# A change to a kernel

A Trainium2 kernel in raw Bass. Each change is traced through the code before it is run; then its result is given, and at the end why.

## The kernel

This version passes the check below. Parts that the changes do not touch are left out, as marked.

~~~python
import concourse.bass as bass
from concourse import mybir
from contextlib import ExitStack
P = 128
EPS = 1e-5
DEN_EPS = 1e-6
def build(nc, x, Wq, bq, Wk, bk, Wv, bv, Wo, bo, g1, be1, g2, be2, W1, c1, W2, c2, gf, bef,
          ln_g, ln_b, bn_g, bn_b, bn_mean, bn_var, Wr, br, W_down, b_down, W_up, b_up, out):
    F32 = mybir.dt.float32
    F32R = mybir.dt.float32r
    I32 = mybir.dt.int32
    ALU = mybir.AluOpType
    ACT = mybir.ActivationFunctionType
    AX = mybir.AxisListType
    SEQS, S, D = x.shape
    L = Wq.shape[0]
    F = W1.shape[2]
    FC = F // P
    DH = D // 16
    UNITS = L * SEQS
    TT = S // P
    E, _, HID = W_down.shape
# ... lines 23 to 25 left out
    with ExitStack() as ctx:
        def sb(name, shape, dt=F32):
            return ctx.enter_context(nc.sbuf_tensor(name, shape, dt))
        def ps(name, shape):
            return ctx.enter_context(nc.psum_tensor(name, shape, F32))
        def sem(name):
            return ctx.enter_context(nc.semaphore(name))
# ... lines 33 to 46 left out
        NVEC = R_C1 + FC * L
        ffn_rows = sb("ffn_rows", [8, D])
        ffn_cols = sb("ffn_cols", [P, 8])
        C_LN_G, C_LN_B, C_BN_G, C_BN_B, C_BN_MEAN, C_BN_VAR, C_GF, C_BEF = range(8)
        cols = sb("cols", [P, NVEC])
        NLV = 7 + FC
# ... lines 53 to 81 left out
        bkv1_bc = sb("bkv1_bc", [P, 2 * D])
        bo_be2 = sb("bo_be2", [P, 1])
        c2_be1 = sb("c2_be1", [P, 1])
        bq_f = sb("bq_f", [P, 2])
        cb1 = sb("cb1", [P, 1])
        c1_f = sb("c1_f", [P, FC])
        colb = sb("colb", [P, FC + 2])
        cb2 = sb("cb2", [P, 1])
        kv1 = sb("kv1", [P, TT, 2 * D + 1])
        k_min = sb("k_min", [P, TT, D])
        k_exp = sb("k_exp", [P, TT, D])
        k_phi = sb("k_phi", [P, TT, D])
        q_exp = sb("q_exp", [P, S])
        q_min = sb("q_min", [P, S])
        q_phi = sb("q_phi", [P, S])
        ksum_blk = sb("ksum_blk", [P, P])
        kv_blk = sb("kv_blk", [P, P])
        kvT_blk = sb("kvT_blk", [P, P])
        kvo = sb("kvo", [P, P])
        den = sb("den", [P, S])
        rden = sb("rden", [P, S])
        q_n = sb("q_n", [P, S])
        sq1 = sb("sq1", [P, S])
        sq1_hi = sb("sq1_hi", [P, S], F32R)
        sq1_lo = sb("sq1_lo", [P, S], F32R)
        hc2 = sb("hc2", [P, S])
        sq2 = sb("sq2", [P, S])
        sq2_hi = sb("sq2_hi", [P, S], F32R)
        sq2_lo = sb("sq2_lo", [P, S], F32R)
        lnv1 = sb("lnv1", [P, S])
        lnv2 = sb("lnv2", [P, S])
        rstd1 = sb("rstd1", [P, S])
# ... lines 114 to 118 left out
        hid = sb("hid", [P, FC, S])
        hid_hi = sb("hid_hi", [P, FC, S], F32R)
        hid_lo = sb("hid_lo", [P, FC, S], F32R)
        kv_ps = [ps(f"kv_ps{i}", [P, TT // 2, 2 * D]) for i in range(2)]
        q_ps = ps("q_ps", [P, S])
        small_ps = ps("small_ps", [P, 512])
        KV_KSUM, KVT, KVO = small_ps[:, 0:P + 1], small_ps[:, 2 * P:3 * P], small_ps[:, 3 * P:4 * P]
        BIAS, COLB = small_ps[:, 0:2 * P], small_ps[:, 2 * P:2 * P + 8]
        att_ps = ps("att_ps", [P, S])
        up_ps = [ps(f"up_ps{i}", [P, S]) for i in range(2)]
        down_ps = ps("down_ps", [P, S])
        names = """const_ready vec_in ffn_vec_in row_in cols_ps cols_ready lv_ready ffn_cols_ps ffn_cols_ready
            bn_stats stats ln_x_s r_x_ready r_x_sq v_xn_ready r_xn_ready r_f_ready
            xn xn_ps xn_hi zf zf_ps zf_fm_s bn_ln bn_rstd bn_chain logit_ps logit softmax_e gate_diag
            gate_ps gate_bc_ready routed expert_in e_down e_hid_s e_up gated
            raw_loaded sp_waited att_fold ffn_fold wqkv_split cg2_split wo_ready w1_split ffnw_split
            attb_ps ffnb_ps attb_ready cb1_ready c1_ready cb2_ready
            kvproj qproj kv_biased kmin kexp kexpm1 kphi qmin qexp qexpm1 qphi
            kv_ps ksumblk kvblk kvt_ps kvt_sb kvo_ps kvo_sb den_ps den_sb rden_s qn att_done
            sq1_s sq1hi_s sq1lo_s var1 lnv1_s rstd1_s z1_s z1hi_s z1lo_s
            up gelu hid_hi_s hid_lo_s down hc2_s sq2_s sq2hi_s sq2lo_s var2 lnv2_s rstd2_s z2_s z2hi_s state x_state
            fin_fold cbf_ps cbf_ready fin_h fin_sq_s fin_var fin_ln_s fin_rstd_s fin_z fin_y fin_out_ps
            fin_gated y_ready out_sent""".split()
        s = {n: sem(n) for n in names}
        def load_layer(sp, l):
            sp.dma_start(raw_att[:, 0, :], Wq[l]).then_inc(s["raw_loaded"], 16)
            sp.dma_start(raw_att[:, 1, :], Wk[l]).then_inc(s["raw_loaded"], 16)
            sp.dma_start(raw_att[:, 2, :], Wv[l]).then_inc(s["raw_loaded"], 16)
            sp.dma_start(raw_att[:, 3, :], Wo[l]).then_inc(s["raw_loaded"], 16)
            sp.dma_start(raw_bkv[0:1, 0:D], bk[l:l + 1, :] if isinstance(l, int) else bk[bass.ds(l, 1), :]).then_inc(s["raw_loaded"], 16)
            sp.dma_start(raw_bkv[0:1, D:2 * D], bv[l:l + 1, :] if isinstance(l, int) else bv[bass.ds(l, 1), :]).then_inc(s["raw_loaded"], 16)
            sp.dma_start(raw_w1[:, :], W1[l]).then_inc(s["raw_loaded"], 16)
            sp.dma_start(raw_w2[:, :, :], W2[l].rearrange("(j p) n -> p j n", p=P)).then_inc(s["raw_loaded"], 16)
        LOADS = 8 * 16
        ATT_STEPS, FFN_STEPS = 7, 7
# ... lines 154 to 175 left out
        def dve_split_wqkv(dve, l, wait_free):
            dve.wait_ge(s["att_fold"], l * ATT_STEPS + 6)
            if wait_free:
                dve.wait_ge(s["qproj"], l * SEQS)
                dve.wait_ge(s["kvproj"], l * SEQS * 2)
            nc.vector.tensor_copy(wqkv_hi[:, :], fold_att[:, :]).then_inc(s["wqkv_split"], 1)
            dve.wait_ge(s["wqkv_split"], l * 2 + 1)
            nc.vector.tensor_tensor(wqkv_lo[:, :], fold_att[:, :], wqkv_hi[:, :].bitcast(F32),
                                    ALU.subtract).then_inc(s["wqkv_split"], 1)
        def dve_split_cg2(dve, l, wait_free):
            dve.wait_ge(s["att_fold"], l * ATT_STEPS + 7)
            if wait_free:
                dve.wait_ge(s["att_done"], l * SEQS)
            nc.vector.tensor_copy(cg2_hi[:, :], fold_cg2[:, :]).then_inc(s["cg2_split"], 1)
            dve.wait_ge(s["cg2_split"], l * 2 + 1)
            nc.vector.tensor_tensor(cg2_lo[:, :], fold_cg2[:, :], cg2_hi[:, :].bitcast(F32),
                                    ALU.subtract).then_inc(s["cg2_split"], 1)
        def dve_fold_wo(dve, l, wait_free):
            dve.wait_ge(s["att_fold"], l * ATT_STEPS + 4)
            if wait_free:
                dve.wait_ge(s["kvo_ps"], l * SEQS)
            nc.vector.tensor_scalar(wo_c[:, :], raw_att[:, 3, :], wo_sum[:, :], None,
                                    ALU.subtract).then_inc(s["wo_ready"], 1)
        def dve_fold_att_biases(dve, l, wait_free):
            dve.wait_ge(s["attb_ps"], l + 1)
            dve.wait_ge(s["ffnb_ps"], l + 1)
            if wait_free:
                dve.wait_ge(s["cb1_ready"], l)
                dve.wait_ge(s["cb2_ready"], l)
                dve.wait_ge(s["c1_ready"], l)
                dve.wait_ge(s["qphi"], l * SEQS)
                dve.wait_ge(s["kv_biased"], l * SEQS * 2)
            nc.vector.tensor_scalar(bkv1_bc[:, 0:D], BIAS[:, 0:D], 1.0, None, ALU.add).then_inc(s["attb_ready"], 1)
# ... lines 209 to 214 left out
        def dve_fold_ffn_first(dve, l, wait_free):
# ... lines 216 to 234 left out
            nc.vector.tensor_tensor(w2_c[:, :, :], raw_w2[:, :, :],
                                    w2_sum[:, :].unsqueeze(2).to_broadcast([P, FC, D]),
                                    ALU.subtract).then_inc(s["ffn_fold"], 1)
        def dve_split_w1(dve, l, wait_free):
            dve.wait_ge(s["ffn_fold"], l * FFN_STEPS + 5)
            if wait_free:
                dve.wait_ge(s["up"], l * SEQS * FC)
            nc.vector.tensor_copy(w1_hi[:, :], fold_w1[:, :]).then_inc(s["w1_split"], 1)
            dve.wait_ge(s["w1_split"], l * 2 + 1)
            nc.vector.tensor_tensor(w1_lo[:, :], fold_w1[:, :], w1_hi[:, :].bitcast(F32),
                                    ALU.subtract).then_inc(s["w1_split"], 1)
        def dve_split_ffn(dve, l, wait_free):
            dve.wait_ge(s["ffn_fold"], l * FFN_STEPS + 7)
            if wait_free:
                dve.wait_ge(s["down"], l * SEQS)
            nc.vector.tensor_copy(cg1_hi[:, :], fold_cg1[:, :]).then_inc(s["ffnw_split"], 1)
            nc.vector.tensor_copy(w2_hi[:, :, :], w2_c[:, :, :]).then_inc(s["ffnw_split"], 1)
            dve.wait_ge(s["ffnw_split"], l * 4 + 1)
            nc.vector.tensor_tensor(cg1_lo[:, :], fold_cg1[:, :], cg1_hi[:, :].bitcast(F32),
                                    ALU.subtract).then_inc(s["ffnw_split"], 1)
            dve.wait_ge(s["ffnw_split"], l * 4 + 2)
            nc.vector.tensor_tensor(w2_lo[:, :, :], w2_c[:, :, :], w2_hi[:, :, :].bitcast(F32),
                                    ALU.subtract).then_inc(s["ffnw_split"], 1)
        def dve_fold_c1(dve, l, wait_free):
            dve.wait_ge(s["attb_ready"], l * 5 + 5)
            if wait_free:
                dve.wait_ge(s["gelu"], l * SEQS * FC)
            nc.vector.tensor_tensor(c1_f[:, :], colb[:, 1:1 + FC], lv_f[:, V_C1:V_C1 + FC],
                                    ALU.add).then_inc(s["c1_ready"], 1)
        def dve_fold_cb2(dve, l, wait_free):
            if wait_free:
                dve.wait_ge(s["hc2_s"], l * SEQS)
            nc.vector.tensor_copy(cb2[:, :], colb[:, 1 + FC:2 + FC]).then_inc(s["cb2_ready"], 1)
        def pe_fold_biases(pe, l, wait_free):
            pe.wait_ge(s["raw_loaded"], l * LOADS + LOADS)
            pe.wait_ge(s["att_fold"], l * ATT_STEPS + 5)
            if wait_free:
                pe.wait_ge(s["kvo_sb"], l * SEQS - 1)
            nc.tensor.matmul(COLB[:, 0:1], raw_att[:, 0, :], lv_a[:, V_BE2P:V_BE2P + 1], start=True, stop=True)
            nc.tensor.matmul(COLB[:, 1:2], centre[:, :], bo_be2[:, :], start=True, stop=True)
# ... lines 275 to 296 left out
        r_f = sb("r_f", [P, SEQS * TT])
        fin_zb = sb("fin_zb", [P, 2, S])
        xn_tm = fin_zb[:, :, :]
        zf_tm = hid[:, 0:2, :]
        zf_fm = gate_tm[:, :, :, :].rearrange("p b s d -> p b (s d)")
        zf_sum = sb("zf_sum", [P, SEQS])
        bn_v = sb("bn_v", [P, 2])
        z_bn = sb("z_bn", [P, SEQS])
        lg = sb("lg", [SEQS, E])
        lg_e = sb("lg_e", [SEQS, E])
        r_cols = sb("r_cols", [SEQS, 6])
        gate_d = sb("gate_d", [SEQS, SEQS])
        gate_bc = sb("gate_bc", [P, SEQS])
        CONSTS = 14
        cbf = sb("cbf", [P, 1])
        fin_sq = sb("fin_sq", [P, 2, S])
        fin_ln = sb("fin_ln", [P, S])
        fin_rstd = sb("fin_rstd", [P, 2, S])
        STATS_GROUPS = [(i, i + 2) for i in range(0, SEQS, 2)]
        def dve_stats(dve, g):
            b0, b1 = STATS_GROUPS[g]
            for b in range(b0, b1):
                if b % 2 == 0:
                    dve.wait_ge(x_in[b // 2], 16)
                for t in range(TT):
                    nc.vector.bn_stats(st[:, b * TT + t, :], x_tm[:, b, t, :]).then_inc(s["bn_stats"], 1)
            for i in range(b0 * TT, b1 * TT):
                dve.wait_ge(s["bn_stats"], i + 1)
                nc.vector.bn_aggr(mv[:, i, :], st[:, i, :]).then_inc(s["stats"], 1)
        def dve_stats_of_xn(dve, g):
            i0, i1 = STATS_GROUPS[g][0] * TT, STATS_GROUPS[g][1] * TT
            dve.wait_ge(s["r_x_ready"], g + 1)
            nc.vector.tensor_tensor(v_xn[:, i0:i1], r_x[:, i0:i1], r_x[:, i0:i1], ALU.mult).then_inc(s["r_x_sq"], 1)
            dve.wait_ge(s["r_x_sq"], g + 1)
            nc.vector.tensor_tensor(v_xn[:, i0:i1], v_xn[:, i0:i1], mv[:, i0:i1, 1], ALU.mult).then_inc(s["v_xn_ready"], 1)
        def dve_r_f(dve, g):
            i0, i1 = STATS_GROUPS[g][0] * TT, STATS_GROUPS[g][1] * TT
            dve.wait_ge(s["r_xn_ready"], g + 1)
            nc.vector.tensor_tensor(r_f[:, i0:i1], r_xn[:, i0:i1], r_x[:, i0:i1], ALU.mult).then_inc(s["r_f_ready"], 1)
        def act_rstd_x(act, g):
            i0, i1 = STATS_GROUPS[g][0] * TT, STATS_GROUPS[g][1] * TT
            act.wait_ge(s["stats"], i1)
            nc.scalar.activation(ln_x[:, i0:i1], mv[:, i0:i1, 1], ACT.Ln, bias=eps_col[:, :]).then_inc(s["ln_x_s"], 1)
            act.wait_ge(s["ln_x_s"], 2 * g + 1)
            nc.scalar.activation(r_x[:, i0:i1], ln_x[:, i0:i1], ACT.Exp, scale=-0.5).then_inc(s["r_x_ready"], 1)
            act.wait_ge(s["v_xn_ready"], g + 1)
            nc.scalar.activation(ln_x[:, i0:i1], v_xn[:, i0:i1], ACT.Ln, bias=eps_col[:, :]).then_inc(s["ln_x_s"], 1)
            act.wait_ge(s["ln_x_s"], 2 * g + 2)
            nc.scalar.activation(r_xn[:, i0:i1], ln_x[:, i0:i1], ACT.Exp, scale=-0.5).then_inc(s["r_xn_ready"], 1)
        LATE_XN = range(4, SEQS)
        def dve_xn(dve, b):
            if b >= 2:
                dve.wait_ge(s["xn_ps"], b - 1)
            for t in range(TT):
                i = b * TT + t
                nc.vector.tensor_scalar(xn_tm[:, b % 2, t * D:(t + 1) * D], x_tm[:, b, t, :], mv[:, i, 0:1],
                                        r_x[:, i:i + 1], ALU.subtract, ALU.mult).then_inc(s["xn"], 1)
        def xn_bank(b):
            return att_ps if b in LATE_XN else up_ps[0]
        def pe_xn_transpose(pe, b):
            pe.wait_ge(s["xn"], TT * (b + 1))
            if b in LATE_XN:
                pe.wait_ge(s["z1_s"], b - 3)
            elif b >= 1:
                pe.wait_ge(s["x_state"], b)
            for t in range(TT):
                last = nc.tensor.transpose(xn_bank(b)[:, t * P:(t + 1) * P], xn_tm[:, b % 2, t * D:(t + 1) * D], ident[:, :])
            last.then_inc(s["xn_ps"], 1)
        def act_xn_hi(act, b):
            act.wait_ge(s["xn_ps"], b + 1)
            nc.scalar.activation(z_hi[:, b, :], xn_bank(b)[:, :], ACT.Identity).then_inc(s["xn_hi"], 1)
        def dve_xn_lo(dve, b):
            dve.wait_ge(s["xn_hi"], b + 1)
            nc.vector.tensor_tensor(z_lo[:, b, :], xn_bank(b)[:, :], z_hi[:, b, :].bitcast(F32),
                                    ALU.subtract).then_inc(s["x_state"], 1)
        def dve_zf(dve, b):
            dve.wait_ge(s["r_f_ready"], b // 2 + 1)
            if b >= 2:
                dve.wait_ge(s["zf_ps"], b - 1)
            for t in range(TT):
                i = b * TT + t
                nc.vector.tensor_scalar(zf_tm[:, b % 2, t * D:(t + 1) * D], x_tm[:, b, t, :], mv[:, i, 0:1],
                                        r_f[:, i:i + 1], ALU.subtract, ALU.mult).then_inc(s["zf"], 1)
        def zf_bank(b):
            return up_ps[0] if b in (5, 7) else down_ps
        def pe_zf_transpose(pe, b):
            pe.wait_ge(s["zf"], TT * (b + 1))
            if b >= 1:
                pe.wait_ge(s["zf_fm_s"], b if b < 5 else b - 1)
            for t in range(TT):
                last = nc.tensor.transpose(zf_bank(b)[:, t * P:(t + 1) * P], zf_tm[:, b % 2, t * D:(t + 1) * D], ident[:, :])
            last.then_inc(s["zf_ps"], 1)
        def act_zf_fm(act, b):
            act.wait_ge(s["zf_ps"], b + 1)
            if b == 0:
                act.wait_ge(s["ffn_cols_ready"], 1)
            nc.scalar.activation(zf_fm[:, b, :], zf_bank(b)[:, :], ACT.Identity,
                                 scale=ffn_cols[:, C_LN_G:C_LN_G + 1], bias=ffn_cols[:, C_LN_B:C_LN_B + 1],
                                 accum_out=zf_sum[:, b:b + 1]).then_inc(s["zf_fm_s"], 1)
        def pe_cols(pe):
            pe.wait_ge(s["const_ready"], CONSTS)
            pe.wait_ge(s["vec_in"], 8 * 16)
            nc.tensor.transpose(small_ps[:, 0:NVEC], vec_rows[0:NVEC, :], ident[0:NVEC, 0:NVEC]).then_inc(s["cols_ps"], 1)
        def pe_ffn_cols(pe):
            pe.wait_ge(s["ffn_vec_in"], 8 * 16)
            nc.tensor.transpose(att_ps[:, 0:8], ffn_rows[:, :], ident[0:8, 0:8]).then_inc(s["ffn_cols_ps"], 1)
# ... lines 403 to 417 left out
        def act_bn_rstd(act):
            act.wait_ge(s["ffn_cols_ready"], 1)
            nc.scalar.activation(bn_v[:, 0:1], ffn_cols[:, C_BN_VAR:C_BN_VAR + 1], ACT.Ln, bias=eps_col[:, :]).then_inc(s["bn_ln"], 1)
            act.wait_ge(s["bn_ln"], 1)
            nc.scalar.activation(bn_v[:, 1:2], bn_v[:, 0:1], ACT.Exp, scale=-0.5).then_inc(s["bn_rstd"], 1)
        def dve_batch_norm(dve):
            ch = s["bn_chain"]
            dve.wait_ge(s["zf_fm_s"], SEQS)
            dve.wait_ge(s["bn_rstd"], 1)
            nc.vector.tensor_scalar(z_bn[:, :], zf_sum[:, :], 1.0 / S, None, ALU.mult).then_inc(ch, 1)
            dve.wait_ge(ch, 1)
            nc.vector.tensor_scalar(z_bn[:, :], z_bn[:, :], ffn_cols[:, C_BN_MEAN:C_BN_MEAN + 1], bn_v[:, 1:2],
                                    ALU.subtract, ALU.mult).then_inc(ch, 1)
            dve.wait_ge(ch, 2)
            nc.vector.tensor_scalar(z_bn[:, :], z_bn[:, :], ffn_cols[:, C_BN_G:C_BN_G + 1],
                                    ffn_cols[:, C_BN_B:C_BN_B + 1], ALU.mult, ALU.add).then_inc(ch, 1)
        def pe_logits(pe):
            pe.wait_ge(s["bn_chain"], 3)
            pe.wait_ge(s["row_in"], 32)
            nc.tensor.matmul(down_ps[0:SEQS, 0:E], z_bn[:, :], wr_sb[:, :], start=True, stop=True).then_inc(s["logit_ps"], 1)
        def act_softmax(act):
            act.wait_ge(s["logit"], 3)
            nc.scalar.activation(lg_e[:, :], lg[:, :], ACT.Exp, bias=r_cols[:, 0:1],
                                 accum_out=r_cols[:, 1:2]).then_inc(s["softmax_e"], 1)
        def pe_gate_bc(pe):
            pe.wait_ge(s["gate_diag"], 1)
            nc.tensor.matmul(down_ps[:, 0:SEQS], ones[0:SEQS, :], gate_d[:, :], start=True, stop=True).then_inc(s["gate_ps"], 1)
        def dve_route(dve):
            lgs = s["logit"]
            dve.wait_ge(s["logit_ps"], 1)
            nc.vector.tensor_tensor(lg[:, :], down_ps[0:SEQS, 0:E], br_bc[:, :], ALU.add).then_inc(lgs, 1)
            dve.wait_ge(lgs, 1)
            nc.vector.reduce_max(r_cols[:, 2:3], lg[:, :], AX.X).then_inc(lgs, 1)
            dve.wait_ge(lgs, 2)
            nc.vector.tensor_scalar(r_cols[:, 0:1], r_cols[:, 2:3], -1.0, None, ALU.mult).then_inc(lgs, 1)
            dve.wait_ge(s["softmax_e"], 1)
            nc.vector.reciprocal(r_cols[:, 3:4], r_cols[:, 1:2]).then_inc(lgs, 1)
            dve.wait_ge(lgs, 4)
            nc.vector.tensor_scalar(lg_e[:, :], lg_e[:, :], r_cols[:, 3:4], None, ALU.mult).then_inc(lgs, 1)
            dve.wait_ge(lgs, 5)
            nc.vector.reduce_max(r_cols[:, 4:5], lg_e[:, :], AX.X).then_inc(lgs, 1)
            dve.wait_ge(lgs, 6)
            nc.vector.tensor_scalar(gate_d[:, :], ident[0:SEQS, 0:SEQS], r_cols[:, 4:5], None, ALU.mult).then_inc(s["gate_diag"], 1)
            nc.vector.tensor_scalar(lg[:, :], lg_e[:, :], r_cols[:, 4:5], None, ALU.is_equal).then_inc(lgs, 1)
            dve.wait_ge(lgs, 7)
            nc.vector.tensor_tensor(lg[:, :], lg[:, :], expert_m8[:, :], ALU.mult).then_inc(lgs, 1)
            dve.wait_ge(lgs, 8)
            nc.vector.tensor_reduce(r_cols[:, 5:6], lg[:, :], AX.X, ALU.min).then_inc(lgs, 1)
            dve.wait_ge(lgs, 9)
            nc.vector.tensor_scalar(expert_i[:, :], r_cols[:, 5:6], float(E), None, ALU.add).then_inc(s["routed"], 1)
            dve.wait_ge(s["gate_ps"], 1)
            nc.vector.tensor_copy(gate_bc[:, :], down_ps[:, 0:SEQS]).then_inc(s["gate_bc_ready"], 1)
        def pe_expert_down(pe, b):
            if b == 0:
                pe.wait_ge(s["expert_in"], SEQS * 64)
            if b >= 2:
                pe.wait_ge(s["e_hid_s"], b - 1)
            if b == 1:
                pe.wait_ge(s["cbf_ready"], 1)
            bank = small_ps if b % 2 else q_ps
            nc.tensor.matmul(bank[0:HID, :], ew_down[:, b, :], zf_fm[:, b, :], start=True, stop=True).then_inc(s["e_down"], 1)
        def dve_expert_relu(dve, b):
            dve.wait_ge(s["e_down"], b + 1)
            if b >= 2:
                dve.wait_ge(s["e_up"], b - 1)
            bank = small_ps if b % 2 else q_ps
            nc.vector.tensor_scalar(e_hid[0:HID, b % 2, :], bank[0:HID, :], eb_down[:, b:b + 1], 0.0,
                                    ALU.add, ALU.max).then_inc(s["e_hid_s"], 1)
        def pe_expert_up(pe, b):
            pe.wait_ge(s["e_hid_s"], b + 1)
            if b >= 2:
                pe.wait_ge(s["gated"], b - 1)
            for t in range(TT):
                last = nc.tensor.matmul(kv_ps[b % 2][:, t // 2, (t % 2) * D:(t % 2 + 1) * D],
                                        e_hid[:, b % 2, t * P:(t + 1) * P], ew_up[:, b, :], start=True, stop=True)
            last.then_inc(s["e_up"], 1)
        def act_expert_silu(act, b):
            act.wait_ge(s["e_up"], b + 1)
            if b == 0:
                act.wait_ge(s["gate_bc_ready"], 1)
            nc.scalar.activation(gate_tm[:, b, :, :], kv_ps[b % 2][:, :, :], ACT.Silu,
                                 scale=gate_bc[:, b:b + 1]).then_inc(s["gated"], 1)
        def dve_final_fold_1(dve):
            dve.wait_ge(s["cg2_split"], L * 2)
            nc.vector.tensor_scalar(fold_cg2[:, :], centre[:, :], layer_vecs[:, L, V_G2P:V_G2P + 1], None,
                                    ALU.mult).then_inc(s["fin_fold"], 1)
            dve.wait_ge(s["att_done"], UNITS)
            dve.wait_ge(s["fin_fold"], 1)
            nc.vector.tensor_copy(cg2_hi[:, :], fold_cg2[:, :]).then_inc(s["fin_fold"], 1)
            dve.wait_ge(s["fin_fold"], 2)
            nc.vector.tensor_tensor(cg2_lo[:, :], fold_cg2[:, :], cg2_hi[:, :].bitcast(F32),
                                    ALU.subtract).then_inc(s["fin_fold"], 1)
        def pe_final_bias(pe):
            pe.wait_ge(s["kvo_sb"], UNITS)
            nc.tensor.matmul(COLB[:, 0:1], centre[:, :], layer_vecs[:, L, V_BE2P:V_BE2P + 1],
                             start=True, stop=True).then_inc(s["cbf_ps"], 1)
        def dve_final_bias(dve):
            dve.wait_ge(s["cbf_ps"], 1)
            nc.vector.tensor_copy(cbf[:, :], COLB[:, 0:1]).then_inc(s["cbf_ready"], 1)
# ... lines 517 to 519 left out
        def pe_final_centre(pe, w):
            pe.wait_ge(s["state"], UNITS - SEQS + w + 1)
            if w == 0:
                pe.wait_ge(s["fin_fold"], 3)
                pe.wait_ge(s["gated"], SEQS)
            if w == 2:
                pe.wait_ge(s["hc2_s"], UNITS)
            if w >= 3:
                pe.wait_ge(s["fin_z"], w - 2)
            three_pass(fin_h_ps[w % 3], cg2_hi[:, :], cg2_lo[:, :], z_hi[:, w, :], z_lo[:, w, :],
                       True, True).then_inc(s["fin_h"], 1)
        def act_final_square(act, w):
            act.wait_ge(s["fin_h"], w + 1)
            if w >= 2:
                act.wait_ge(s["fin_var"], w - 1)
            nc.scalar.activation(fin_sq[:, w % 2, :], fin_h_ps[w % 3], ACT.Square,
                                 bias=cbf[:, :]).then_inc(s["fin_sq_s"], 1)
        def pe_final_var(pe, w):
            pe.wait_ge(s["fin_sq_s"], w + 1)
            if w >= 2:
                pe.wait_ge(s["fin_ln_s"], w - 1)
            nc.tensor.matmul(fin_var_ps[w % 2][:, :], mean_f32[:, :], fin_sq[:, w % 2, :],
                             start=True, stop=True).then_inc(s["fin_var"], 1)
        def act_final_rstd(act, w):
            act.wait_ge(s["fin_var"], w + 1)
            if w >= 1:
                act.wait_ge(s["fin_rstd_s"], w)
            nc.scalar.activation(fin_ln[:, :], fin_var_ps[w % 2][:, :], ACT.Ln, bias=eps_col[:, :]).then_inc(s["fin_ln_s"], 1)
            act.wait_ge(s["fin_ln_s"], w + 1)
            if w >= 2:
                act.wait_ge(s["fin_z"], w - 1)
            nc.scalar.activation(fin_rstd[:, w % 2, :], fin_ln[:, :], ACT.Exp, scale=-0.5).then_inc(s["fin_rstd_s"], 1)
        def dve_final_z(dve, w):
            dve.wait_ge(s["fin_rstd_s"], w + 1)
            if w >= 2:
                dve.wait_ge(s["fin_out_ps"], w - 1)
            nc.vector.scalar_tensor_tensor(fin_zb[:, w % 2, :], fin_h_ps[w % 3], cbf[:, :], fin_rstd[:, w % 2, :],
                                           ALU.add, ALU.mult).then_inc(s["fin_z"], 1)
            dve.wait_ge(s["fin_z"], w + 1)
            nc.vector.tensor_scalar(fin_zb[:, w % 2, :], fin_zb[:, w % 2, :], ffn_cols[:, C_GF:C_GF + 1],
                                    ffn_cols[:, C_BEF:C_BEF + 1], ALU.mult, ALU.add).then_inc(s["fin_y"], 1)
        def pe_final_transpose(pe, w):
            pe.wait_ge(s["fin_y"], w + 1)
            if w >= 2:
                pe.wait_ge(s["fin_gated"], w - 1)
            for t in range(TT):
                last = nc.tensor.transpose(fin_out_ps[w % 2][:, t * P:(t + 1) * P],
                                           fin_zb[:, w % 2, t * P:(t + 1) * P], ident[:, :])
            last.then_inc(s["fin_out_ps"], 1)
        def dve_final_gate(dve, w):
            dve.wait_ge(s["fin_out_ps"], w + 1)
            nc.vector.tensor_tensor(gate_tm[:, w], fin_out_ps[w % 2][:, :].rearrange("p (t d) -> p t d", d=D), gate_tm[:, w],
                                    ALU.mult).then_inc(s["fin_gated"], 1)
        def pool_final_residual(pool, w):
            pool.wait_ge(s["fin_gated"], w + 1)
            nc.gpsimd.tensor_tensor(gate_tm[:, w], gate_tm[:, w], x_tm[:, w], ALU.add).then_inc(s["y_ready"], 1)
        def three_pass(dst, w_hi, w_lo, a_hi, a_lo, start, stop):
            nc.tensor.matmul(dst, w_hi, a_hi, start=start, stop=False)
            nc.tensor.matmul(dst, w_lo, a_hi, start=False, stop=False)
            return nc.tensor.matmul(dst, w_hi, a_lo, start=False, stop=stop)
        def is_unit(u):
            return not isinstance(u, int) or 0 <= u < UNITS
        def after_first(u):
            return not isinstance(u, int) or u > 0
        def p_is_not(p, n):
            return not isinstance(p, int) or p != n
        def is_layer(l):
            return not isinstance(l, int) or l < L
# ... lines 588 to 602 left out
        def pe_q(pe, u, b):
            if after_first(u):
                pe.wait_ge(s["qphi"], u)
            three_pass(q_ps[:, :], wqkv_hi[:, 0:D], wqkv_lo[:, 0:D], z_hi[:, b, :], z_lo[:, b, :],
                       True, True).then_inc(s["qproj"], 1)
        def pe_kv_ksum(pe, u, half):
            if half == 0:
                pe.wait_ge(s["kphi"], u + 1)
                if after_first(u):
                    pe.wait_ge(s["kvo_sb"], u)
            for t in (2 * half, 2 * half + 1):
                last = nc.tensor.matmul(KV_KSUM, k_phi[:, t, :], kv1[:, t, D:2 * D + 1], start=(t == 0), stop=(t == TT - 1))
            if half == 1:
                last.then_inc(s["kv_ps"], 1)
        def pe_kv_transpose(pe, u):
            pe.wait_ge(s["kvblk"], u + 1)
            nc.tensor.transpose(KVT, kv_blk[:, :], ident[:, :]).then_inc(s["kvt_ps"], 1)
        def pe_kvo_den(pe, u):
            pe.wait_ge(s["kvt_sb"], u + 1)
            nc.tensor.matmul(KVO, kvT_blk[:, :], wo_c[:, :], start=True, stop=True).then_inc(s["kvo_ps"], 1)
            pe.wait_ge(s["qphi"], u + 1)
            if is_unit(u - 1):
                pe.wait_ge(s["lnv1_s"], u)
            nc.tensor.matmul(up_ps[1][:, :], ksum_blk[:, :], q_phi[:, :], start=True, stop=True).then_inc(s["den_ps"], 1)
        def pe_att(pe, u, b):
            if isinstance(u, int) and u == 0:
                pe.wait_ge(s["ffn_cols_ready"], 1)
            if isinstance(u, int) and u + 3 in LATE_XN:
                pe.wait_ge(s["x_state"], u + 4)
            if after_first(u):
                pe.wait_ge(s["z1_s"], u)
            three_pass(att_ps[:, :], cg2_hi[:, :], cg2_lo[:, :], z_hi[:, b, :], z_lo[:, b, :], True, False)
            pe.wait_ge(s["kvo_sb"], u + 1)
            pe.wait_ge(s["qn"], u + 1)
            nc.tensor.matmul(att_ps[:, :], kvo[:, :], q_n[:, :], start=False, stop=True).then_inc(s["att_done"], 1)
        def pe_var2(pe, u):
            if is_unit(u + 1):
                pe.wait_ge(s["gelu"], (u + 2) * FC - 1)
            pe.wait_ge(s["sq2lo_s"], u + 1)
            nc.tensor.matmul(up_ps[0][:, :], mean_mat[:, :], sq2_hi[:, :], start=True, stop=False)
            nc.tensor.matmul(up_ps[0][:, :], mean_mat[:, :], sq2_lo[:, :], start=False, stop=True).then_inc(s["var2"], 1)
        def pe_var1(pe, u):
            if is_unit(u - 1):
                pe.wait_ge(s["gelu"], u * FC)
            pe.wait_ge(s["sq1lo_s"], u + 1)
            nc.tensor.matmul(up_ps[1][:, :], mean_mat[:, :], sq1_hi[:, :], start=True, stop=False)
            nc.tensor.matmul(up_ps[1][:, :], mean_mat[:, :], sq1_lo[:, :], start=False, stop=True).then_inc(s["var1"], 1)
        def pe_up(pe, u, b, chunks):
            if chunks[0] == 0:
                pe.wait_ge(s["z1lo_s"], u + 1)
                if is_unit(u + 1):
                    pe.wait_ge(s["den_sb"], u + 2)
                else:
                    pe.wait_ge(s["lnv1_s"], u + 1)
# ... lines 657 to 663 left out
        def pe_down(pe, u, b):
            if after_first(u):
                pe.wait_ge(s["hc2_s"], u)
            three_pass(down_ps[:, :], cg1_hi[:, :], cg1_lo[:, :], z1_hi[:, b % 2, :], z1_lo[:, b % 2, :], True, False)
            for j in range(FC):
                pe.wait_ge(s["hid_lo_s"], u * FC + j + 1)
                last = three_pass(down_ps[:, :], w2_hi[:, j, :], w2_lo[:, j, :], hid_hi[:, j, :], hid_lo[:, j, :],
                                  False, j == FC - 1)
            last.then_inc(s["down"], 1)
# ... lines 673 to 716 left out
        def act_gelu(act, u, chunks):
            for j in chunks:
                act.wait_ge(s["up"], u * FC + j + 1)
                if after_first(u):
                    act.wait_ge(s["hid_lo_s"], (u - 1) * FC + j + 1)
                nc.scalar.activation(hid[:, j, :], up_ps[j % 2][:, :], ACT.Gelu,
                                     bias=c1_f[:, j:j + 1]).then_inc(s["gelu"], 1)
        def act_ln_var2(act, v):
            act.wait_ge(s["var2"], v + 1)
            nc.scalar.activation(lnv2[:, :], up_ps[0][:, :], ACT.Ln, bias=eps_col[:, :]).then_inc(s["lnv2_s"], 1)
        def act_rstd2(act, v):
            act.wait_ge(s["lnv2_s"], v + 1)
            if after_first(v):
                act.wait_ge(s["z2_s"], v)
            nc.scalar.activation(rstd2[:, :], lnv2[:, :], ACT.Exp, scale=-0.5).then_inc(s["rstd2_s"], 1)
        def act_hc2(act, u):
            act.wait_ge(s["down"], u + 1)
            if after_first(u):
                act.wait_ge(s["z2_s"], u)
            nc.scalar.activation(hc2[:, :], down_ps[:, :], ACT.Identity, bias=cb2[:, :]).then_inc(s["hc2_s"], 1)
        def act_period(act, l, b, between=None):
# ... lines 738 to 747 left out
            if ln1:
                act.wait_ge(s["var1"], p)
                nc.scalar.activation(lnv1[:, :], up_ps[1][:, :], ACT.Ln, bias=eps_col[:, :]).then_inc(s["lnv1_s"], 1)
            if ln2:
                act_rstd2(act, v)
# ... lines 753 to 757 left out
            if att:
                act.wait_ge(s["den_ps"], p + 1)
                nc.scalar.activation(den[:, :], up_ps[1][:, :], ACT.Ln, bias=den_eps_col[:, :]).then_inc(s["den_sb"], 1)
                act.wait_ge(s["den_sb"], p + 1)
                if after_first(p):
                    act.wait_ge(s["qn"], p)
                nc.scalar.activation(rden[:, :], den[:, :], ACT.Exp, scale=-1.0).then_inc(s["rden_s"], 1)
            if proj:
                act.wait_ge(s["kmin"], p + 2)
# ... lines 767 to 770 left out
                if after_first(p + 1):
                    act.wait_ge(s["qphi"], p + 1)
                nc.scalar.activation(q_exp[:, :], q_min[:, :], ACT.Exp).then_inc(s["qexp"], 1)
            if att and is_unit(p - 1) and p_is_not(p, 1):
# ... lines 775 to 781 left out
            if att:
                act.wait_ge(s["att_done"], p + 1)
                if b == 0:
                    act.wait_ge(s["cb1_ready"], l + 1)
# ... lines 786 to 788 left out
        def dve_kv_bias(dve, u):
            if after_first(u):
                dve.wait_ge(s["kv_ps"], u)
            for i in range(2):
                dve.wait_ge(s["kvproj"], u * 2 + i + 1)
                nc.vector.tensor_tensor(kv1[:, 2 * i:2 * i + 2, 0:2 * D], kv_ps[i][:, :, :],
                                        bkv1_bc[:, :].unsqueeze(1).to_broadcast([P, 2, 2 * D]),
                                        ALU.add).then_inc(s["kv_biased"], 1)
        def dve_k_min(dve, u):
            if after_first(u):
                dve.wait_ge(s["kexp"], u)
            dve.wait_ge(s["kv_biased"], u * 2 + 2)
            nc.vector.tensor_scalar(k_min[:, :, :], kv1[:, :, 0:D], 1.0, None, ALU.min).then_inc(s["kmin"], 1)
        def dve_q_min(dve, u):
            dve.wait_ge(s["qproj"], u + 1)
            if after_first(u):
                dve.wait_ge(s["qexp"], u)
            nc.vector.tensor_scalar(q_min[:, :], q_ps[:, :], bq_f[:, 0:1], 0.0, ALU.add, ALU.min).then_inc(s["qmin"], 1)
        def dve_k_phi(dve, u, between=None):
            dve.wait_ge(s["kexp"], u + 1)
            nc.vector.tensor_scalar(k_exp[:, :, :], k_exp[:, :, :], -1.0, 1.0, ALU.add, ALU.add).then_inc(s["kexpm1"], 1)
            if between:
                between()
            dve.wait_ge(s["kexpm1"], u + 1)
            nc.vector.tensor_tensor(k_phi[:, :, :], k_exp[:, :, :], kv1[:, :, 0:D], ALU.max).then_inc(s["kphi"], 1)
        def dve_q_phi(dve, u):
            dve.wait_ge(s["qexp"], u + 1)
            nc.vector.tensor_scalar(q_exp[:, :], q_exp[:, :], -1.0, 1.0, ALU.add, ALU.add).then_inc(s["qexpm1"], 1)
            dve.wait_ge(s["qexpm1"], u + 1)
            if after_first(u):
                dve.wait_ge(s["qn"], u)
            nc.vector.scalar_tensor_tensor(q_phi[:, :], q_ps[:, :], bq_f[:, 1:2], q_exp[:, :],
                                           ALU.add, ALU.max).then_inc(s["qphi"], 1)
        def dve_blocks(dve, u):
            dve.wait_ge(s["kv_ps"], u + 1)
            if after_first(u):
                dve.wait_ge(s["den_ps"], u)
            nc.vector.tensor_scalar(ksum_blk[:, :], head_mask[:, :], KV_KSUM[:, D:D + 1], None, ALU.mult).then_inc(s["ksumblk"], 1)
            nc.vector.tensor_tensor(kv_blk[:, :], KV_KSUM[:, 0:D], head_mask[:, :], ALU.mult).then_inc(s["kvblk"], 1)
        def dve_hid_hi(dve, u, chunks):
            if after_first(u):
                dve.wait_ge(s["down"], u)
            for j in chunks:
                dve.wait_ge(s["gelu"], u * FC + j + 1)
                nc.vector.tensor_copy(hid_hi[:, j, :], hid[:, j, :]).then_inc(s["hid_hi_s"], 1)
        def dve_kvt(dve, u):
            dve.wait_ge(s["kvt_ps"], u + 1)
            if after_first(u):
                dve.wait_ge(s["kvo_ps"], u)
            nc.vector.tensor_copy(kvT_blk[:, :], KVT).then_inc(s["kvt_sb"], 1)
        def dve_kvo(dve, u):
            dve.wait_ge(s["kvo_ps"], u + 1)
            if after_first(u):
                dve.wait_ge(s["att_done"], u)
            nc.vector.tensor_copy(kvo[:, :], KVO).then_inc(s["kvo_sb"], 1)
        def dve_sq2_hi(dve, v):
            dve.wait_ge(s["sq2_s"], v + 1)
            if after_first(v):
                dve.wait_ge(s["var2"], v)
            nc.vector.tensor_copy(sq2_hi[:, :], sq2[:, :]).then_inc(s["sq2hi_s"], 1)
        def dve_z2(dve, v):
            dve.wait_ge(s["rstd2_s"], v + 1)
            if after_first(v):
                dve.wait_ge(s["state"], v)
            nc.vector.tensor_tensor(z2[:, :], hc2[:, :], rstd2[:, :], ALU.mult).then_inc(s["z2_s"], 1)
        def dve_z2_hi(dve, v, b):
            dve.wait_ge(s["z2_s"], v + 1)
            nc.vector.tensor_copy(z_hi[:, b, :], z2[:, :]).then_inc(s["z2hi_s"], 1)
        def dve_period(dve, l, b, early=None, between=None):
            p = l * SEQS + b
            att, ffn, ln1, ln2, proj = is_unit(p), is_unit(p - 2), is_unit(p - 1), is_unit(p - 3), is_unit(p + 1)
            u, v = p - 2, p - 3
            fold = is_layer(l + 1)
            folded = not isinstance(l, int) or 0 < l < L
            if ln2:
                dve_sq2_hi(dve, v)
            if ln1:
                dve.wait_ge(s["sq1_s"], p)
                if after_first(p - 1):
                    dve.wait_ge(s["var1"], p - 1)
                nc.vector.tensor_copy(sq1_hi[:, :], sq1[:, :]).then_inc(s["sq1hi_s"], 1)
                dve.wait_ge(s["sq1hi_s"], p)
                nc.vector.tensor_tensor(sq1_lo[:, :], sq1[:, :], sq1_hi[:, :].bitcast(F32),
                                        ALU.subtract).then_inc(s["sq1lo_s"], 1)
            if early:
                early()
            if b == 0 and folded:
                dve_split_cg2(dve, l, True)
            if b == 2 and folded:
                dve_split_ffn(dve, l, True)
# ... lines 879 to 915 left out
            if att:
                dve.wait_ge(s["rden_s"], p + 1)
                if after_first(p):
                    dve.wait_ge(s["att_done"], p)
                nc.vector.tensor_tensor(q_n[:, :], q_phi[:, :], rden[:, :], ALU.mult).then_inc(s["qn"], 1)
            if proj:
                dve_k_phi(dve, p + 1, (lambda: dve_kvo(dve, p)) if att else None)
# ... lines 923 to 937 left out
        def pool_sq2_lo(pool, v):
            pool.wait_ge(s["sq2hi_s"], v + 1)
            if after_first(v):
                pool.wait_ge(s["var2"], v)
            nc.gpsimd.tensor_tensor(sq2_lo[:, :], sq2[:, :], sq2_hi[:, :].bitcast(F32),
                                    ALU.subtract).then_inc(s["sq2lo_s"], 1)
        def pool_hid_lo(pool, u):
            if after_first(u):
                pool.wait_ge(s["down"], u)
            for j in range(FC):
                pool.wait_ge(s["hid_hi_s"], u * FC + j + 1)
                nc.gpsimd.tensor_tensor(hid_lo[:, j, :], hid[:, j, :], hid_hi[:, j, :].bitcast(F32),
                                        ALU.subtract).then_inc(s["hid_lo_s"], 1)
        def pool_z2_lo(pool, v, b):
            pool.wait_ge(s["z2hi_s"], v + 1)
            nc.gpsimd.tensor_tensor(z_lo[:, b, :], z2[:, :], z_hi[:, b, :].bitcast(F32),
                                    ALU.subtract).then_inc(s["state"], 1)
        def pool_sq2(pool, u):
            pool.wait_ge(s["hc2_s"], u + 1)
            if after_first(u):
                pool.wait_ge(s["sq2lo_s"], u)
            nc.gpsimd.tensor_tensor(sq2[:, :], hc2[:, :], hc2[:, :], ALU.mult).then_inc(s["sq2_s"], 1)
        def pool_period(pool, l, b):
            p = l * SEQS + b
            ffn, ln1, ln2 = is_unit(p - 2), is_unit(p - 1), is_unit(p - 3)
            u, v = p - 2, p - 3
            if ln2:
                pool_sq2_lo(pool, v)
            if ffn:
                pool_hid_lo(pool, u)
            if ln1:
                pool.wait_ge(s["z1hi_s"], p)
                nc.gpsimd.tensor_tensor(z1_lo[:, (b - 1) % 2, :], z1[:, :], z1_hi[:, (b - 1) % 2, :].bitcast(F32),
                                        ALU.subtract).then_inc(s["z1lo_s"], 1)
            if ln2:
                pool_z2_lo(pool, v, (b - 3) % SEQS)
            if ffn:
                pool_sq2(pool, u)
        with nc.Block() as block:
            @block.sync
            def _(sp):
                def load_x(i):
                    sp.dma_start(x_tm[:, 2 * i:2 * i + 2, :, :], x_dram[:, 2 * i:2 * i + 2]).then_inc(x_in[i], 16)
# ... lines 981 to 1021 left out
            def _(pool):
                c = s["const_ready"]
                nc.gpsimd.memset(ident[:, :], 0.0).then_inc(c, 1)
                nc.gpsimd.memset(ones[:, :], 1.0).then_inc(c, 1)
                nc.gpsimd.memset(mean_f32[:, :], 1.0 / D).then_inc(c, 1)
                nc.gpsimd.memset(eps_col[:, :], EPS).then_inc(c, 1)
                nc.gpsimd.memset(neg1_col[:, :], -1.0).then_inc(c, 1)
                nc.gpsimd.memset(den_eps_col[:, :], DEN_EPS).then_inc(c, 1)
                nc.gpsimd.iota(expert_m8[:, :], pattern=[[1, E]], base=-E, channel_multiplier=0,
                               allow_small_or_imprecise_dtypes=True).then_inc(c, 1)
# ... lines 1032 to 1037 left out
                nc.gpsimd.affine_select(out=head_mask[:, :], in_=head_mask[:, :], pattern=[[DH, D // DH], [0, DH]],
                                        compare_op=ALU.is_ge, fill=0.0, base=DH - 1, channel_multiplier=-1).then_inc(c, 1)
                nc.gpsimd.tensor_tensor(centre[:, :], ident[:, :], mean_f32[:, :], ALU.subtract).then_inc(c, 1)
                nc.gpsimd.memset(kv1[:, :, 2 * D:2 * D + 1], 1.0).then_inc(c, 1)
                nc.gpsimd.tensor_copy(mean_mat[:, :], mean_f32[:, :]).then_inc(c, 1)
                pool.wait_ge(c, 13)
                nc.gpsimd.memset(e_hid[HID:HID + 1, :, :], 1.0).then_inc(c, 1)
                for b in range(SEQS):
                    pool_period(pool, 0, b)
# ... lines 1047 to 1073 left out
                def late_transposes():
                    pe_xn_transpose(pe, 4)
                    pe_zf_transpose(pe, 4)
# ... lines 1077 to 1131 left out
                def late_copies():
                    act_xn_hi(act, 4)
                    act_zf_fm(act, 4)
                    act_rstd_x(act, 3)
# ... lines 1136 to 1170 left out
            def _(dve):
# ... lines 1172 to 1195 left out
                def stats_and_zf():
                    dve_zf(dve, 1)
                    dve_stats(dve, 2)
# ... lines 1199 to 1202 left out
                dve_xn_lo(dve, 2)
                dve_xn(dve, 3)
                dve_zf(dve, 3)
                dve_r_f(dve, 2)
                dve_xn_lo(dve, 3)
                def within_period_1():
                    dve_zf(dve, 4)
                    dve_stats(dve, 3)
                    dve_xn_lo(dve, 4)
                    dve_stats_of_xn(dve, 3)
                dve_period(dve, 0, 1, lambda: dve_xn(dve, 4), within_period_1)
                dve_zf(dve, 5)
                dve_r_f(dve, 3)
                dve_zf(dve, 6)
                dve_zf(dve, 7)
                dve_batch_norm(dve)
                dve_route(dve)
                dve_split_w1(dve, 0, False)
                dve_split_ffn(dve, 0, False)
                dve_fold_c1(dve, 0, False)
                dve_fold_cb2(dve, 0, False)
                for b in range(2, 5):
                    dve_period(dve, 0, b, lambda: dve_xn(dve, b + 3))
                    dve_xn_lo(dve, b + 3)
                for b in range(5, SEQS):
                    dve_period(dve, 0, b)
                with dve.Fori(1, L - 1) as l:
                    for b in range(SEQS):
                        dve_period(dve, l, b)
                for b in range(SEQS):
                    dve_period(dve, L - 1, b)
                dve_period(dve, L, 0, lambda: dve_final_fold_1(dve))
                last = UNITS - 1
                dve_final_bias(dve)
                dve_expert_relu(dve, 0)
                dve_expert_relu(dve, 1)
                dve_sq2_hi(dve, last - 1)
# ... lines 1240 to 1255 left out
NAMES = ("x", "Wq", "bq", "Wk", "bk", "Wv", "bv", "Wo", "bo", "g1", "be1", "g2", "be2", "W1", "c1", "W2", "c2",
         "gf", "bef")
FFN_NAMES = ("ln_g", "ln_b", "bn_g", "bn_b", "bn_mean", "bn_var", "Wr", "br", "W_down", "b_down", "W_up", "b_up")
def kernel(**inputs):
# ... lines 1260 to 1264 left out
    for name in [f"L0_attn_{n}" for n in NAMES] + [f"L0_ffn_{n}" for n in FFN_NAMES]:
        a = np.ascontiguousarray(inputs[name])
        arrays[f"in_{name}"] = a
        args.append(nc.dram_tensor(f"in_{name}", a.shape, mybir.dt.from_np(a.dtype), kind="ExternalInput").ap())
    shape = inputs["L0_attn_x"].shape
    out = nc.dram_tensor("out_y", shape, mybir.dt.float32, kind="ExternalOutput").ap()
# ... lines 1271 to 1274 left out
~~~

## The check

Each version is built for the chip and then run in the instruction-level simulator with its race detector on. The run must end, and the outputs must be finite and agree with the reference within bounds. A version can fail by a data race, a semaphore race, a deadlock, NaN or inf, wrong values, a read of memory that it has not written, or a refusal by the build. The simulator fills memory that was never written with NaN and refuses most reads of bytes that still belong to an earlier tile.

## Change 1, to the kernel above

~~~diff
--- before.py
+++ after.py
@@ -94,7 +94,11 @@
         q_exp = sb("q_exp", [P, S])
         q_min = sb("q_min", [P, S])
         q_phi = sb("q_phi", [P, S])
+        q_phi_hi = sb("q_phi_hi", [P, S], F32R)
+        q_phi_lo = sb("q_phi_lo", [P, S], F32R)
         ksum_blk = sb("ksum_blk", [P, P])
+        ksum_hi = sb("ksum_hi", [P, P], F32R)
+        ksum_lo = sb("ksum_lo", [P, P], F32R)
         kv_blk = sb("kv_blk", [P, P])
         kvT_blk = sb("kvT_blk", [P, P])
         kvo = sb("kvo", [P, P])
@@ -134,7 +138,7 @@
             raw_loaded sp_waited att_fold ffn_fold wqkv_split cg2_split wo_ready w1_split ffnw_split
             attb_ps ffnb_ps attb_ready cb1_ready c1_ready cb2_ready
             kvproj qproj kv_biased kmin kexp kexpm1 kphi qmin qexp qexpm1 qphi
-            kv_ps ksumblk kvblk kvt_ps kvt_sb kvo_ps kvo_sb den_ps den_sb rden_s qn att_done
+            kv_ps ksumblk ksum_hi_s ksum_lo_s qphi_hi_s qphi_lo_s kvblk kvt_ps kvt_sb kvo_ps kvo_sb den_ps den_sb rden_s qn att_done
             sq1_s sq1hi_s sq1lo_s var1 lnv1_s rstd1_s z1_s z1hi_s z1lo_s
             up gelu hid_hi_s hid_lo_s down hc2_s sq2_s sq2hi_s sq2lo_s var2 lnv2_s rstd2_s z2_s z2hi_s state x_state
             fin_fold cbf_ps cbf_ready fin_h fin_sq_s fin_var fin_ln_s fin_rstd_s fin_z fin_y fin_out_ps
@@ -309,9 +313,9 @@
         gate_bc = sb("gate_bc", [P, SEQS])
         CONSTS = 14
         cbf = sb("cbf", [P, 1])
-        fin_sq = sb("fin_sq", [P, 2, S])
+        fin_sq = hid[:, 0:2, :]
         fin_ln = sb("fin_ln", [P, S])
-        fin_rstd = sb("fin_rstd", [P, 2, S])
+        fin_rstd = hid[:, 2:4, :]
         STATS_GROUPS = [(i, i + 2) for i in range(0, SEQS, 2)]
         def dve_stats(dve, g):
             b0, b1 = STATS_GROUPS[g]
@@ -620,10 +624,12 @@
         def pe_kvo_den(pe, u):
             pe.wait_ge(s["kvt_sb"], u + 1)
             nc.tensor.matmul(KVO, kvT_blk[:, :], wo_c[:, :], start=True, stop=True).then_inc(s["kvo_ps"], 1)
-            pe.wait_ge(s["qphi"], u + 1)
+            pe.wait_ge(s["ksum_lo_s"], u + 1)
+            pe.wait_ge(s["qphi_lo_s"], u + 1)
             if is_unit(u - 1):
                 pe.wait_ge(s["lnv1_s"], u)
-            nc.tensor.matmul(up_ps[1][:, :], ksum_blk[:, :], q_phi[:, :], start=True, stop=True).then_inc(s["den_ps"], 1)
+            three_pass(up_ps[1][:, :], ksum_hi[:, :], ksum_lo[:, :], q_phi_hi[:, :], q_phi_lo[:, :],
+                       True, True).then_inc(s["den_ps"], 1)
         def pe_att(pe, u, b):
             if isinstance(u, int) and u == 0:
                 pe.wait_ge(s["ffn_cols_ready"], 1)
@@ -819,12 +825,19 @@
                 dve.wait_ge(s["qn"], u)
             nc.vector.scalar_tensor_tensor(q_phi[:, :], q_ps[:, :], bq_f[:, 1:2], q_exp[:, :],
                                            ALU.add, ALU.max).then_inc(s["qphi"], 1)
+        def dve_q_phi_hi(dve, u):
+            dve.wait_ge(s["qphi"], u + 1)
+            if after_first(u):
+                dve.wait_ge(s["den_ps"], u)
+            nc.vector.tensor_copy(q_phi_hi[:, :], q_phi[:, :]).then_inc(s["qphi_hi_s"], 1)
         def dve_blocks(dve, u):
             dve.wait_ge(s["kv_ps"], u + 1)
             if after_first(u):
                 dve.wait_ge(s["den_ps"], u)
             nc.vector.tensor_scalar(ksum_blk[:, :], head_mask[:, :], KV_KSUM[:, D:D + 1], None, ALU.mult).then_inc(s["ksumblk"], 1)
             nc.vector.tensor_tensor(kv_blk[:, :], KV_KSUM[:, 0:D], head_mask[:, :], ALU.mult).then_inc(s["kvblk"], 1)
+            dve.wait_ge(s["ksumblk"], u + 1)
+            nc.vector.tensor_copy(ksum_hi[:, :], ksum_blk[:, :]).then_inc(s["ksum_hi_s"], 1)
         def dve_hid_hi(dve, u, chunks):
             if after_first(u):
                 dve.wait_ge(s["down"], u)
@@ -836,6 +849,8 @@
             if after_first(u):
                 dve.wait_ge(s["kvo_ps"], u)
             nc.vector.tensor_copy(kvT_blk[:, :], KVT).then_inc(s["kvt_sb"], 1)
+            nc.vector.tensor_tensor(ksum_lo[:, :], ksum_blk[:, :], ksum_hi[:, :].bitcast(F32),
+                                    ALU.subtract).then_inc(s["ksum_lo_s"], 1)
         def dve_kvo(dve, u):
             dve.wait_ge(s["kvo_ps"], u + 1)
             if after_first(u):
@@ -860,6 +875,8 @@
             u, v = p - 2, p - 3
             fold = is_layer(l + 1)
             folded = not isinstance(l, int) or 0 < l < L
+            if att:
+                dve_q_phi_hi(dve, p)
             if ln2:
                 dve_sq2_hi(dve, v)
             if ln1:
@@ -961,6 +978,12 @@
             p = l * SEQS + b
             ffn, ln1, ln2 = is_unit(p - 2), is_unit(p - 1), is_unit(p - 3)
             u, v = p - 2, p - 3
+            if is_unit(p):
+                pool.wait_ge(s["qphi_hi_s"], p + 1)
+                if after_first(p):
+                    pool.wait_ge(s["den_ps"], p)
+                nc.gpsimd.tensor_tensor(q_phi_lo[:, :], q_phi[:, :], q_phi_hi[:, :].bitcast(F32),
+                                        ALU.subtract).then_inc(s["qphi_lo_s"], 1)
             if ln2:
                 pool_sq2_lo(pool, v)
             if ffn:
@@ -1215,12 +1238,12 @@
                 dve_r_f(dve, 3)
                 dve_zf(dve, 6)
                 dve_zf(dve, 7)
-                dve_batch_norm(dve)
-                dve_route(dve)
                 dve_split_w1(dve, 0, False)
                 dve_split_ffn(dve, 0, False)
                 dve_fold_c1(dve, 0, False)
                 dve_fold_cb2(dve, 0, False)
+                dve_batch_norm(dve)
+                dve_route(dve)
                 for b in range(2, 5):
                     dve_period(dve, 0, b, lambda: dve_xn(dve, b + 3))
                     dve_xn_lo(dve, b + 3)
~~~

### Trace

1. Hunks in order.
 - SBUF adds `q_phi_hi`, `q_phi_lo` ([P, S] F32R) and `ksum_hi`, `ksum_lo` ([P, P] F32R).
 - Names add `ksum_hi_s`, `ksum_lo_s`, `qphi_hi_s`, `qphi_lo_s`.
 - `fin_sq` and `fin_rstd` become views `hid[:, 0:2, :]` and `hid[:, 2:4, :]`.
 - `pe_kvo_den` waits for `ksum_lo_s` and `qphi_lo_s` in place of `qphi`, and runs `three_pass` into `up_ps[1]`.
 - `dve_q_phi_hi` is new and is called first in `dve_period` when `att` holds.
 - `dve_blocks` ends with a wait for `ksumblk` and the copy into `ksum_hi`.
 - `dve_kvt` ends with the subtraction into `ksum_lo`.
 - `pool_period` starts with the subtraction into `q_phi_lo`.
 - `dve_batch_norm` and `dve_route` move behind the two splits, `dve_fold_c1` and `dve_fold_cb2`.

2. Space and shapes. With S = TT*P = 512, the additions are 2048+2048+512+512 = 5120 bytes per partition. The two removed [P, 2, 512] fp32 tensors free 8192 bytes. The sum falls by 3072 bytes. `hid[:, 2:4, :]` needs FC of at least 4. F comes from the input shape, which is not printed, so nothing is decided here.

3. Operand legality. The new split copies go fp32 to F32R in SBUF, the form of `w1_hi`. Pool's subtraction touches only `q_phi`, `q_phi_hi` and `q_phi_lo`, all in SBUF, so its lack of a PSUM port does not matter. `three_pass` gives F32R to both operands and starts with `start=True`, so its two later passes accumulate in the same bank. All passes cover [P, 512] fp32, exactly one bank of 2 KiB. These operands are consistent.

4. Is `q_phi` overwritten while Pool still reads it? For u = 1, `dve_q_phi` waits for `qn` >= 1. `qn` for unit 0 needs `rden_s` 1, which needs `den_sb` 1 and `den_ps` 1. The matmul behind `den_ps` waits for `qphi_lo_s` >= 1, incremented by Pool's read. The same chain holds for a middle unit u through value u. Closed by `pe.wait_ge(s["qphi_lo_s"], u + 1)`.

5. Are `q_phi_hi` and `q_phi_lo` overwritten while PE reads them? In period p > 0 both writers wait for `den_ps` >= p, and that increment sits on the third pass of unit p-1. Since matmuls complete in program order, all three passes are over. Does this wait stall the queues? Period 0 needs only `qphi` 1, produced by the projection of unit 0. Period 1 needs `den_ps` 1, produced from period 0's DVE and Pool work. At p = UNITS `att` and `is_unit(p)` are both false. No cycle appears in these lines.

6. Same-engine dependencies in `dve_q_phi_hi`: it reads `q_phi`, written by the DVE itself. `dve.wait_ge(s["qphi"], u + 1)` precedes it. In `dve_blocks`, the `ksum_hi` copy reads `ksum_blk` behind `dve.wait_ge(s["ksumblk"], u + 1)`. Both are guarded.

7. What guards `ksum_hi` before `ksum_lo` is computed? For u = 0 the DVE issues, in order: `ksum_blk` write (`ksumblk` = 1), `kv_blk` write (`kvblk` = 1), the wait for `ksumblk` 1, then the copy into `ksum_hi` (`ksum_hi_s` = 1). PE's transpose waits only for `kvblk` >= 1, and that increment is issued before the `ksum_hi` copy. `kvt_ps` 1 can therefore be raised without the copy having completed. `dve_kvt` waits for `kvt_ps` 1, copies `KVT` into `kvT_blk`, and then reads `ksum_hi[:, :].bitcast(F32)`.

8. Does another wait carry the copy's completion? The diff creates `ksum_hi_s`, but no printed line waits on it. The copy into `kvT_blk` before the read increments `kvt_sb`, and the DVE does not wait for that either. The Trainium skill's VectorE page states that the pipeline flush after an op does not make a same-engine read-after-write safe, and that a semaphore or one intervening DVE op removes the stale read as measured. Here one intervening DVE op exists, so silicon may return right data. That measurement is not an ordering edge, however, and the check looks for accesses that nothing orders.

9. Could the unseen middle of `dve_period` add an edge? The order of `dve_blocks` and `dve_kvt` is in left-out lines, so a self-wait on a later DVE increment could lie between them. None is printed. Every printed same-engine read-after-write around it (`wqkv_split`, `w1_split`, `kexpm1`, `sq1hi_s`, `z2_s`) has its own wait, whereas this one has none. For u = 1 and a middle u the count pattern is identical; the missing edge recurs with every unit. The write of `ksum_hi` at u+1 against PE's read is covered by `den_ps` >= u+1.

10. Does the moved route block lose an order? `dve_route` ends by reading `down_ps[:, 0:SEQS]` into `gate_bc`. Earlier, all `ffnw_split` increments followed that read in the DVE queue. Now `ffnw_split` reaches 4 before `dve_batch_norm` starts. `pe_down(0)` has no `hc2_s` wait, because `after_first(0)` is false, and its first `three_pass` writes `down_ps` before any `hid_lo_s` wait.

11. Does `z1lo_s` or `den_sb` restore that order? `pe_up` for unit 0 needs `z1lo_s` 1 and `den_sb` 2, both reachable from period 1, ahead of route. Gelu needs `c1_ready`, which also precedes route now. Only something from DVE period 2, such as `sq1lo_s` 2 through `pe_var1(1)`, would put `pe_down(0)` behind the gate copy. Its place in `pe_period` is left out. So the bank reuse is a second possible race, not a certain one.

12. Do the moved folds deadlock? They wait for `ffn_fold` 5 and 7 and `attb_ready` 5, raised by earlier folds; `dve_batch_norm` waits for `zf_fm_s` 8 and `bn_rstd`. None of the moved printed folds waits on `routed` or `gate_bc_ready`. `zf_tm` in `hid` is read by the transposes behind `zf_fm_s` 8. The first gelu writes `hid`, and previously reached through `c1_ready` it sat behind batch norm's wait for `zf_fm_s` 8. Now `c1_ready` comes first. ACT issues `act_zf_fm(7)` itself, which waits for `zf_ps` 8; if it precedes gelu in the ACT queue the order holds, though that place is left out.

13. Final aliases. `act_final_square(0)` writes `hid[:, 0, :]` after `fin_h` 1. `pe_final_centre(0)` waits for `state`, `fin_fold` and `gated`. If `pe_down(last)` precedes it in PE's queue, the `hid_lo_s` waits cover Pool's and DVE's reads. The `w == 2` wait for `hc2_s` shows nothing for w = 0 and 1. The PE tail is left out, so this remains open.

14. Weighing. The finding met first is the `ksum_hi` read in `dve_kvt` at unit 0, whose semaphore `ksum_hi_s` has no waiter. It recurs for every unit; only an unseen wait or an explicit drain could cover it. The `down_ps` reuse by `pe_down(0)` and the `hid` aliases are weaker, order-dependent risks of the same kind. No printed count points to a deadlock or a build refusal. The forecast is that the race detector reports an unordered access.

Verdict before the run: it fails with a data race (chance of passing: 17 in 100).

### Result

The version failed with a data race.

~~~text
RaceCondition: Single-core race (core 0)
READ(ksum_hi) without proper synchronization with prior op WRITE(ksum_hi) which is DVE instruction #97, but this READ is only synchronized with DVE instructions through #96.
Prior Instruction I-5019 : DVE TensorCopy wait:S[ksumblk]>=1 out=[dt.float32r@ksum_hi_set:[[128, 128], [1, 128]]] in=[dt.float32@ksum_blk_set:[[128, 128], [1, 128]]]  update:S[ksum_hi_s]++1
Current Instruction I-5022 : DVE TensorTensor out=[dt.float32r@ksum_lo_set:[[128, 128], [1, 128]]] in=[dt.float32@ksum_blk_set:[[128, 128], [1, 128]], dt.float32@ksum_hi_set:[[128, 128], [1, 128]]] op=AluOpType.subtract  update:S[ksum_lo_s]++1
~~~

## Trying a fix

Steps 7 and 8 found this fault. `I-5019` is the copy into `ksum_hi`, DVE instruction #97, and `I-5022` is `dve_kvt`'s subtraction into `ksum_lo`, ordered only through #96. The added subtraction needs a wait for `ksum_hi_s` before it.

~~~diff
--- before.py
+++ after.py
@@ -850,4 +850,5 @@
                 dve.wait_ge(s["kvo_ps"], u)
             nc.vector.tensor_copy(kvT_blk[:, :], KVT).then_inc(s["kvt_sb"], 1)
+            dve.wait_ge(s["ksum_hi_s"], u + 1)
             nc.vector.tensor_tensor(ksum_lo[:, :], ksum_blk[:, :], ksum_hi[:, :].bitcast(F32),
                                     ALU.subtract).then_inc(s["ksum_lo_s"], 1)
~~~

`dve_blocks` raises `ksum_hi_s` once per unit, so the count u + 1 names exactly the copy that the subtraction reads. The copy precedes the wait in the DVE queue, since `kvt_ps` depends on `kvblk` from the same helper, so no deadlock is added. The reuse of `down_ps` by the moved route block and the views of `hid` rest on left-out order and could still show a second race. Chance of passing: 79 in 100.

The patched version passed the check.

The run confirms that the one added wait orders the read of `ksum_hi`, and that neither `down_ps` nor the views of `hid` raise a second race in the simulator; the patched version was not run on a chip. The patch cures the fault and keeps every part of the change. It gives up only the freedom to issue the subtraction before the copy has completed. The moved route block and the views were not tested alone.

## Why change 1 failed

The deciding rule comes from the message: DVE queue order is not accepted as proof that an earlier write completed. The VectorE page of the Trainium skill agrees, for its drain does not make a same-engine read-after-write safe. Before the change neither `ksum_hi` nor its read existed. PE read `ksum_blk` directly, behind its wait for `kvt_sb`; that count rests on `kvblk`, whose write the DVE issues after the write of `ksum_blk`. The copy into `ksum_hi` is issued after `kvblk`, so what the DVE learns from its wait for `kvt_ps`, which rests on `kvblk`, stops one instruction short of it, as the message's "through #96" shows.

On a chip, not run, harm is unlikely. That page measured that one intervening DVE op removes the stale read, and the `kvT_blk` copy intervenes. This is an observation, not an ordering guarantee, and the page also says AWS's compiler treats such a read as needing a semaphore.

The trace in hindsight. Steps 7 and 8 decided it, and both hold.

Step 9's doubt about an unseen self-wait is settled: none covered the read. Steps 11 to 13 rested on left-out lines, including the claim "Gelu needs `c1_ready`", whose wait is not in the printed `act_gelu`. The patched version keeps the moved `dve_route`, the early `ffnw_split` and the `hid` aliases, so the checker reports no `down_ps` or `hid` race there; which lines order them is not printed, and the chip is not settled by it.

To carry over. When a hi/lo split is added, check that some wait before the second half proves that the first half has completed. The first half's own semaphore is the plainest; a count that can only be reached after that completion serves as well. A round trip through PE that starts from an increment issued before the first half proves nothing about it.
